# Reordering the SyncEngine's loads and stores of expert blocks in the routed-expert phase of a raw-Bass ViT layer

A Trainium2 kernel in raw Bass, reviewed for correctness before it was run.

## The reference

~~~python
import numpy as np
import jax
import jax.numpy as jnp
def _softmax(x, axis=-1):
    return jax.nn.softmax(x, axis=axis)
def _gelu(x):
    return jax.nn.gelu(x, approximate=True)
def _silu(x):
    return jax.nn.silu(x)
def _sigmoid(x):
    return jax.nn.sigmoid(x)
def _layernorm(x, axis=-1, eps=1e-05):
    m = jnp.mean(x, axis=axis, keepdims=True)
    v = jnp.var(x, axis=axis, keepdims=True)
    return (x - m) / jnp.sqrt(v + eps)
def _scatter_add(tgt, idx, src, axis=0):
    return tgt.at[idx].add(src)
def _segment_sum(src, seg, n):
    return jax.ops.segment_sum(src, seg, n)
kernel_name = 'mk_vit_tower_d1_tok_img1024_r4_26cbeb'
def setup_inputs(seed: int=0):
    np.random.seed(seed)
    _w = jnp.asarray
    def _rec_inputs():
        import jax
        import jax.numpy as jnp
        _rk = jax.random.key(seed)
        x = -0.00016672 + 0.999947 * jax.random.normal(jax.random.fold_in(_rk, 1), (32, 3, 112, 112), jnp.float32)
        return x
    x = _rec_inputs()
    def _L0_tok_setup():
        import jax, jax.numpy as jnp
        import numpy as np
        IMG = 96
        P = 16
        C = 3
        D = 256
        B = 64
        key = jax.random.key(seed)
        kx, kw, kb = jax.random.split(key, 3)
        fan_in = C * P * P
        bound = 1.0 / np.sqrt(fan_in)
        x = jax.random.normal(kx, (B, C, IMG, IMG), dtype=jnp.float32)
        W = jax.random.uniform(kw, (D, fan_in), dtype=jnp.float32, minval=-bound, maxval=bound)
        b = jax.random.uniform(kb, (D,), dtype=jnp.float32, minval=-bound, maxval=bound)
        return {'x': x, 'W': W, 'b': b}
    _L0_tok_all = _L0_tok_setup()
    _L0_tok_in = {k: v for k, v in _L0_tok_all.items() if k in ('W', 'b')}
    del _L0_tok_all
    def _L0_attn_setup():
        import jax, jax.numpy as jnp
        import numpy as np
        import math
        N_EMBD = 256
        N_HEAD = 16
        HEAD_DIM = N_EMBD // N_HEAD // 2
        DEPTH = 1
        LAMBDA_INIT = 0.8 - 0.6 * math.exp(-0.3 * (DEPTH - 1))
        EPS = 1e-05
        key = jax.random.key(seed)
        ks = jax.random.split(key, 8)
        B, T, C = (4, 256, N_EMBD)
        x = jax.random.normal(ks[0], (B, T, C), dtype=jnp.float32)
        w_attn = jax.random.normal(ks[1], (C, 3 * C), dtype=jnp.float32) * (1.0 / math.sqrt(C))
        w_proj = jax.random.normal(ks[2], (C, C), dtype=jnp.float32) * (1.0 / math.sqrt(C))
        lambda_q1 = jax.random.normal(ks[3], (HEAD_DIM,), dtype=jnp.float32) * 0.1
        lambda_q2 = jax.random.normal(ks[4], (HEAD_DIM,), dtype=jnp.float32) * 0.1
        lambda_k1 = jax.random.normal(ks[5], (HEAD_DIM,), dtype=jnp.float32) * 0.1
        lambda_k2 = jax.random.normal(ks[6], (HEAD_DIM,), dtype=jnp.float32) * 0.1
        gamma = jnp.ones((2 * HEAD_DIM,), dtype=jnp.float32)
        return {'x': x, 'w_attn': w_attn, 'w_proj': w_proj, 'lambda_q1': lambda_q1, 'lambda_q2': lambda_q2, 'lambda_k1': lambda_k1, 'lambda_k2': lambda_k2, 'gamma': gamma}
    _L0_attn_all = _L0_attn_setup()
    _L0_attn_in = {k: v for k, v in _L0_attn_all.items() if k in ('w_attn', 'w_proj', 'lambda_q1', 'lambda_q2', 'lambda_k1', 'lambda_k2', 'gamma')}
    del _L0_attn_all
    def _L0_ffn_setup():
        import jax, jax.numpy as jnp
        import numpy as np
        DIM = 256
        MOE_HID = 128
        SHARED_HID = 512
        N_EXPERTS = 16
        TOP_K = 2
        NORM_TOPK_PROB = True
        key = jax.random.key(seed)
        ks = jax.random.split(key, 9)
        s = 0.02
        x = jax.random.normal(ks[0], (2, 256, DIM), dtype=jnp.float32)
        Wg = jax.random.normal(ks[1], (N_EXPERTS, DIM), dtype=jnp.float32) * s
        We_gate = jax.random.normal(ks[2], (N_EXPERTS, MOE_HID, DIM), dtype=jnp.float32) * s
        We_up = jax.random.normal(ks[3], (N_EXPERTS, MOE_HID, DIM), dtype=jnp.float32) * s
        We_down = jax.random.normal(ks[4], (N_EXPERTS, DIM, MOE_HID), dtype=jnp.float32) * s
        Ws_gate = jax.random.normal(ks[5], (SHARED_HID, DIM), dtype=jnp.float32) * s
        Ws_up = jax.random.normal(ks[6], (SHARED_HID, DIM), dtype=jnp.float32) * s
        Ws_down = jax.random.normal(ks[7], (DIM, SHARED_HID), dtype=jnp.float32) * s
        Wsg = jax.random.normal(ks[8], (1, DIM), dtype=jnp.float32) * s
        return {'x': x, 'Wg': Wg, 'We_gate': We_gate, 'We_up': We_up, 'We_down': We_down, 'Ws_gate': Ws_gate, 'Ws_up': Ws_up, 'Ws_down': Ws_down, 'Wsg': Wsg}
    _L0_ffn_all = _L0_ffn_setup()
    _L0_ffn_in = {k: v for k, v in _L0_ffn_all.items() if k in ('Wg', 'We_gate', 'We_up', 'We_down', 'Ws_gate', 'Ws_up', 'Ws_down', 'Wsg')}
    del _L0_ffn_all
    return {'x': x, 'L0_tok_W': _L0_tok_in['W'], 'L0_tok_b': _L0_tok_in['b'], 'L0_attn_w_attn': _L0_attn_in['w_attn'], 'L0_attn_w_proj': _L0_attn_in['w_proj'], 'L0_attn_lambda_q1': _L0_attn_in['lambda_q1'], 'L0_attn_lambda_q2': _L0_attn_in['lambda_q2'], 'L0_attn_lambda_k1': _L0_attn_in['lambda_k1'], 'L0_attn_lambda_k2': _L0_attn_in['lambda_k2'], 'L0_attn_gamma': _L0_attn_in['gamma'], 'L0_ffn_Wg': _L0_ffn_in['Wg'], 'L0_ffn_We_gate': _L0_ffn_in['We_gate'], 'L0_ffn_We_up': _L0_ffn_in['We_up'], 'L0_ffn_We_down': _L0_ffn_in['We_down'], 'L0_ffn_Ws_gate': _L0_ffn_in['Ws_gate'], 'L0_ffn_Ws_up': _L0_ffn_in['Ws_up'], 'L0_ffn_Ws_down': _L0_ffn_in['Ws_down'], 'L0_ffn_Wsg': _L0_ffn_in['Wsg']}
def reference(x, L0_tok_W, L0_tok_b, L0_attn_w_attn, L0_attn_w_proj, L0_attn_lambda_q1, L0_attn_lambda_q2, L0_attn_lambda_k1, L0_attn_lambda_k2, L0_attn_gamma, L0_ffn_Wg, L0_ffn_We_gate, L0_ffn_We_up, L0_ffn_We_down, L0_ffn_Ws_gate, L0_ffn_Ws_up, L0_ffn_Ws_down, L0_ffn_Wsg):
    import jax
    import jax.numpy as jnp
    def _L0_tok_ref(x, W, b):
        import jax, jax.numpy as jnp
        import numpy as np
        IMG = 96
        P = 16
        C = 3
        D = 256
        B = 64
        Bsz, Cc, H, Wd = x.shape
        gh, gw = (H // P, Wd // P)
        patches = x.reshape(Bsz, Cc, gh, P, gw, P).transpose(0, 2, 4, 1, 3, 5)
        patches = patches.reshape(Bsz, gh * gw, Cc * P * P)
        return jnp.einsum('bnf,df->bnd', patches, W) + b
    def _L0_attn_ref(x, w_attn, w_proj, lambda_q1, lambda_q2, lambda_k1, lambda_k2, gamma):
        import jax, jax.numpy as jnp
        import numpy as np
        import math
        N_EMBD = 256
        N_HEAD = 16
        HEAD_DIM = N_EMBD // N_HEAD // 2
        DEPTH = 1
        LAMBDA_INIT = 0.8 - 0.6 * math.exp(-0.3 * (DEPTH - 1))
        EPS = 1e-05
        B, T, C = x.shape
        H, hd = (N_HEAD, HEAD_DIM)
        qkv = x @ w_attn
        q, k, v = jnp.split(qkv, 3, axis=-1)
        q = q.reshape(B, T, 2 * H, hd).transpose(0, 2, 1, 3)
        k = k.reshape(B, T, 2 * H, hd).transpose(0, 2, 1, 3)
        v = v.reshape(B, T, H, 2 * hd).transpose(0, 2, 1, 3)
        q = q * hd ** (-0.5)
        att = jnp.einsum('bhtd,bhsd->bhts', q, k) * (1.0 / math.sqrt(hd))
        causal = jnp.tril(jnp.ones((T, T), dtype=bool))
        att = jnp.where(causal, att, -jnp.inf)
        att = jax.nn.softmax(att, axis=-1)
        lam1 = jnp.exp(jnp.sum(lambda_q1 * lambda_k1))
        lam2 = jnp.exp(jnp.sum(lambda_q2 * lambda_k2))
        lambda_full = lam1 - lam2 + LAMBDA_INIT
        att = att.reshape(B, H, 2, T, T)
        att = att[:, :, 0] - lambda_full * att[:, :, 1]
        out = jnp.einsum('bhts,bhsd->bhtd', att, v)
        rms = jax.lax.rsqrt(jnp.mean(out * out, axis=-1, keepdims=True) + EPS)
        out = out * rms * gamma
        out = (1.0 - LAMBDA_INIT) * out
        out = out.transpose(0, 2, 1, 3).reshape(B, T, C)
        return out @ w_proj
    def _L0_ffn_ref(x, Wg, We_gate, We_up, We_down, Ws_gate, Ws_up, Ws_down, Wsg):
        import jax, jax.numpy as jnp
        import numpy as np
        DIM = 256
        MOE_HID = 128
        SHARED_HID = 512
        N_EXPERTS = 16
        TOP_K = 2
        NORM_TOPK_PROB = True
        B, S, D = x.shape
        xt = x.reshape(-1, D)
        gates = jax.nn.softmax(xt @ Wg.T, axis=-1)
        scores, inds = jax.lax.top_k(gates, TOP_K)
        if NORM_TOPK_PROB:
            scores = scores / jnp.sum(scores, axis=-1, keepdims=True)
        g = jnp.einsum('td,ehd->teh', xt, We_gate)
        u = jnp.einsum('td,ehd->teh', xt, We_up)
        h = jax.nn.silu(g) * u
        y_all = jnp.einsum('teh,edh->ted', h, We_down)
        y_sel = jnp.take_along_axis(y_all, inds[:, :, None], axis=1)
        y = jnp.sum(y_sel * scores[:, :, None], axis=1)
        shared = jax.nn.silu(xt @ Ws_gate.T) * (xt @ Ws_up.T) @ Ws_down.T
        y = y + jax.nn.sigmoid(xt @ Wsg.T) * shared
        return y.reshape(B, S, D)
    h = _L0_tok_ref(x, L0_tok_W, L0_tok_b)
    h = h + _L0_attn_ref(_layernorm(h, axis=-1), L0_attn_w_attn, L0_attn_w_proj, L0_attn_lambda_q1, L0_attn_lambda_q2, L0_attn_lambda_k1, L0_attn_lambda_k2, L0_attn_gamma)
    h = h + _L0_ffn_ref(_layernorm(h, axis=-1), L0_ffn_Wg, L0_ffn_We_gate, L0_ffn_We_up, L0_ffn_We_down, L0_ffn_Ws_gate, L0_ffn_Ws_up, L0_ffn_Ws_down, L0_ffn_Wsg)
    return h
_drawn_inputs = setup_inputs
def setup_inputs(seed=0):
    import zlib
    import numpy as np
    out = dict(_drawn_inputs(seed))
    spreads = {'L0_attn_gamma': (1.0, 0.2)}
    factors = {'L0_attn_lambda_q1': 3.704,
     'L0_attn_lambda_q2': 6.018,
     'L0_attn_lambda_k1': 7.092,
     'L0_ffn_Wg': 6.968,
     'L0_ffn_We_gate': 6.686,
     'L0_ffn_We_up': 6.469,
     'L0_ffn_We_down': 6.463,
     'L0_ffn_Ws_gate': 4.851,
     'L0_ffn_Ws_up': 4.825,
     'L0_ffn_Ws_down': 4.817,
     'L0_ffn_Wsg': 8.0}
    for name, (base, spread) in spreads.items():
        noise = np.random.default_rng([zlib.crc32(name.encode()), seed]).standard_normal(out[name].shape)
        drawn = base * np.exp(spread * noise) if base else spread * noise
        out[name] = jnp.asarray(drawn.astype(out[name].dtype))
    for name, factor in factors.items():
        out[name] = (out[name] * factor).astype(out[name].dtype)
    return out
~~~

## The kernel before

This version deadlocked:

~~~text
DeadlockException: Deadlock detected!
simulate(): machine quiescent with 6 timeline(s) still parked — deadlock:
  core 0 I-1855: parked on SemWait { wait: SyncWait { sync_type: semaphore, id: 213, ant_name: Some("b_turned"), wait_mode: sem_ge_imm, wait_value: Some(4), wait_reg: None }, receive_overhead_ns: 4 }
  core 0 I-3920: parked on SemWait { wait: SyncWait { sync_type: semaphore, id: 214, ant_name: Some("b_hi"), wait_mode: sem_ge_imm, wait_value: Some(4), wait_reg: None }, receive_overhead_ns: 7 }
  core 0 I-3922: parked on DeviceAcquire { device: Engine { engine: DVE, component: WAIT_STAGE }, role: OTHER, parts: DeviceParts { mask: 65535, mode: 0 } }
  core 0 I-6722: parked on SemWait { wait: SyncWait { sync_type: semaphore, id: 212, ant_name: Some("bx_in1"), wait_mode: sem_ge_imm, wait_value: Some(32), wait_reg: None }, receive_overhead_ns: 12 }
  core 0 I-7242: parked on SemWait { wait: SyncWait { sync_type: semaphore, id: 223, ant_name: Some("b_ykept"), wait_mode: sem_ge_reg, wait_value: None, wait_reg: Some("SP_tmp_680") }, receive_overhead_ns: 0 }
  core 0 I-926: parked on SemWait { wait: SyncWait { sync_type: semaphore, id: 224, ant_name: Some("by_out0"), wait_mode: sem_ge_imm, wait_value: Some(320), wait_reg: None }, receive_overhead_ns: 8 }
  Core 0: ACT waits for PE, PE waits for SP, SP waits for ACT.
  The program has branches, so an instruction said to be still to come may never run.
[cut]
~~~

Parts that the change does not touch are left out, as marked.

~~~python
from contextlib import ExitStack
import concourse.bass as bass
from concourse import mybir
F32 = mybir.dt.float32
F32R = mybir.dt.float32r
BF16 = mybir.dt.bfloat16
I32 = mybir.dt.int32
U32 = mybir.dt.uint32
ALU = mybir.AluOpType
ACT = mybir.ActivationFunctionType
AX = mybir.AxisListType
IMAGES, S, D, PIX = 32, 49, 256, 768
TOK = IMAGES * S
TT = 2 * S
NT = TOK // TT
KP = PIX // 128
KD = D // 128
HP = 8
VW = 34
SLOT = 64
PARTS = 6
QPART = (0, 0, 1, 1, 0, 2)
KPART = (0, 1, 0, 1, 2, 0)
CHUNK = 4 * S
NCHUNK = TOK // CHUNK
E, TOPK, HID, SH_HID = 16, 2, 128, 512
BLK = 128
NBLK = (TOK * TOPK + E * (BLK - 1)) // BLK
SH = 8 * S
NSH = TOK // SH
SB = SH_HID // 128
EGU = E * KD * 2 * HID
WE = EGU + E * D
SGU = SB * KD * 2 * HID
WSH = SGU + SB * D
STG = 1024
EPS = 1e-5
LAMBDA_INIT = 0.8 - 0.6
BIG = -1e30
C_ID = 0
C_UP = C_ID + 128
C_ONE = C_UP + 128
C_SEL = C_ONE + 128
C_MASK = C_SEL + 128
C_RESET = C_MASK + S
C_IOTA = C_RESET + E * NT
C_BLK = C_IOTA + E
C_END = C_BLK + NBLK
def constants():
    import numpy as np
    c = np.zeros((128, C_END), np.float32)
    p = np.arange(128)
# ... lines 53 to 58 left out
    c[:, C_IOTA:C_IOTA + E] = np.arange(E)
    c[:, C_BLK:C_BLK + NBLK] = np.arange(NBLK)
    return c
def build(nc, xt, wt, tb, wa, wp, gam, lam, wg, we, wsh, cst, out):
    ctx = ExitStack()
    with ctx:
        V, A, T, G, SP = nc.vector, nc.scalar, nc.tensor, nc.gpsimd, nc.sync
        def sem(name):
            return ctx.enter_context(nc.semaphore(name))
        def bc(ap, shape):
            return ap.broadcast_to(shape)
        slots_x = nc.dram_tensor("slots_x", (NBLK * BLK, D), F32, kind="Internal").ap()
        slots_y = nc.dram_tensor("slots_y", (NBLK * BLK, D), F32, kind="Internal").ap()
        h2_dram = nc.dram_tensor("h2_dram", (TOK, D), F32, kind="Internal").ap()
        acc_dram = nc.dram_tensor("acc_dram", (TOK, D), F32, kind="Internal").ap()
        def keep(name, shape, dt=F32):
            return ctx.enter_context(nc.sbuf_tensor(name, shape, dt))
# ... lines 76 to 85 left out
        sig = keep("sig", [TT, NT])
        eid = keep("eid", [1, NBLK], I32)
        one_bf = keep("one_bf", [128, 128], BF16)
        up_bf = keep("up_bf", [128, 128], BF16)
        early = ExitStack()
        def ea(name, shape, dt=F32):
            return early.enter_context(nc.sbuf_tensor(name, shape, dt))
# ... lines 93 to 120 left out
        def fa(name, shape, dt=F32):
            return first.enter_context(nc.sbuf_tensor(name, shape, dt))
# ... lines 123 to 138 left out
        PT = [ea(f"PT{n}", [TT, 4, 128]) for n in range(2)]
# ... lines 140 to 167 left out
        def la(name, shape, dt=F32):
            return ctx.enter_context(nc.sbuf_tensor(name, shape, dt))
# ... lines 170 to 174 left out
        def ma(name, shape, dt=F32):
            return middle.enter_context(nc.sbuf_tensor(name, shape, dt))
# ... lines 177 to 181 left out
        with nc.sbuf_tensor("ecmp", [1, NBLK, E], F32) as ecmp:
# ... lines 183 to 200 left out
        slotr = ma("slotr", [TT, TOPK, NT])
        esum = ma("esum", [1, NBLK])
        dl = ma("dl", [TT, NT])
        ed = ma("ed", [TT, NT])
# ... lines 205 to 220 left out
        bank = [ctx.enter_context(nc.psum_tensor(f"bank{n}", [128, 512], F32)) for n in range(8)]
# ... lines 222 to 240 left out
        qk_made, part0, rest1, part1, part2 = (sem(n) for n in ("qk_made", "part0", "rest1", "part1", "part2"))
        stacked = [sem(f"stacked{n}") for n in range(2)]
        vx_in = [sem(f"vx_in{n}") for n in range(4)]
        scored, maxed, centred, turned, exped, weighed = (
            sem(n) for n in ("scored", "maxed", "centred", "turned", "exped", "weighed"))
        rz_done, on_done, att_done = sem("rz_done"), sem("on_done"), sem("att_done")
        sq_done, ms_done, ms2_done, ln_done, r0_done = (
            sem(n) for n in ("sq_done", "ms_done", "ms2_done", "ln_done", "r0_done"))
        newton = sem("newton")
        ao_done, ao_turned, aT_hi, aT_lo, projected = (
            sem(n) for n in ("ao_done", "ao_turned", "aT_hi", "aT_lo", "projected"))
        h2_done, st2_done, mv2_done, ve2_done, ln2_done, q0_done = (
            sem(n) for n in ("h2_done", "st2_done", "mv2_done", "ve2_done", "ln2_done", "q0_done"))
        hn2_kept = sem("hn2_kept")
        newton2, hn2_done, hn2_turned, h2T_done, h2T_hi, h2T_lo = (
            sem(n) for n in ("newton2", "hn2_done", "hn2_turned", "h2T_done", "h2T_hi", "h2T_lo"))
        gated, logit_done = sem("gated"), sem("logit_done")
        h2_out = [sem(f"h2_out{n}") for n in range(2)]
        gate_diff, slots_known, eids_known, weights_known, routing = (
            sem(n) for n in ("gate_diff", "slots_known", "eids_known", "weights_known", "routing"))
        chosen = sem("chosen")
        counted, e_exp = sem("counted"), sem("e_exp")
        scattered = sem("scattered")
        stg_in = [sem(f"stg_in{n}") for n in range(3)]
        w_hi, w_lo = sem("w_hi"), sem("w_lo")
        sh_g, sh_u, sh_silu, sh_h, sh_hi, sh_lo, sh_y, sh_acc = (
            sem(n) for n in ("sh_g", "sh_u", "sh_silu", "sh_h", "sh_hi", "sh_lo", "sh_y", "sh_acc"))
        h2_in = [sem(f"h2_in{n}") for n in range(2)]
        acc_out = [sem(f"acc_out{n}") for n in range(2)]
        bx_in = [sem(f"bx_in{n}") for n in range(2)]
        b_turned, b_hi, b_lo, b_gu, b_silu, b_h, b_hturned, b_hhi, b_hlo, b_y, b_ykept = (
            sem("b_" + n) for n in ("turned", "hi", "lo", "gu", "silu", "h", "hturned", "hhi", "hlo", "y", "ykept"))
        by_out = [sem(f"by_out{n}") for n in range(2)]
        acc_in = [sem(f"acc_in{n}") for n in range(2)]
        y_in = [sem(f"y_in{n}") for n in range(2)]
        part_sum, fin_done = sem("part_sum"), sem("fin_done")
        fin_out = [sem(f"fin_out{n}") for n in range(2)]
        def need(eng, s, value):
            if isinstance(value, int) and value <= 0:
                return
            eng.wait_ge(s, value)
        NZ = NBLK * BLK // (128 * 5)
        assert NZ == NT // 2
        NW, NS = WE // STG, WSH // STG
        def blocks(eng, steps):
            def turn(b, par):
                for ahead, step in steps:
                    if isinstance(b, int) and not 0 <= b + ahead < NBLK:
                        continue
                    step(b + ahead, (par + ahead) % 2)
            for b in range(-1, 4):
                turn(b, b % 2)
            with eng.Fori(2, NBLK // 2 - 1) as t:
                turn(2 * t, 0)
                turn(2 * t + 1, 1)
            for b in range(NBLK - 2, NBLK + 2):
                turn(b, b % 2)
        POSTS = {0: [("P", -2)], 1: [("N", -2)], 2: [("G", -2), ("R", -1)], 3: [("A", -1)],
                 4: [("P", -1)], 5: [("N", -1)], 6: [("G", -1), ("R", 0)], 7: [("A", 0)]}
        def attention(eng, lag0=None, lag1=None, lag2=None, qk=None, post=None):
            def at(step, c, k, cc):
                if k < 0:
                    c, k, cc = c - 1, k + 8, 1 - cc
                if step and not (isinstance(c, int) and not 0 <= c < NCHUNK):
                    step(c, k, cc)
            def chunk(c, cc, last=False):
                for k in range(8):
                    at(lag0, c, k, cc)
                    at(lag1, c, k - 1, cc)
                    at(lag2, c, k - 2, cc)
                    if qk and k < 4 and not last:
                        qk(c + 1, k, 1 - cc)
                    for what, ahead in POSTS[k]:
                        tile = 2 * c + ahead
                        if post and not (isinstance(tile, int) and tile < 0):
                            post(what, tile, ahead % 2, c, k, last)
            chunk(0, 0)
            chunk(1, 1)
            with eng.Fori(1, NCHUNK // 2 - 1) as s:
                chunk(2 * s, 0)
                chunk(2 * s + 1, 1)
            chunk(NCHUNK - 2, 0)
            chunk(NCHUNK - 1, 1, last=True)
            at(lag1, NCHUNK - 1, 7, 1)
            at(lag2, NCHUNK - 1, 6, 1)
            at(lag2, NCHUNK - 1, 7, 1)
            if post:
                for what, tile in (("P", NT - 2), ("N", NT - 2), ("G", NT - 2), ("R", NT - 1), ("A", NT - 1),
                                   ("P", NT - 1), ("N", NT - 1), ("G", NT - 1)):
                    post(what, tile, tile % 2, NCHUNK - 1, 8, True)
        block = ctx.enter_context(nc.Block())
        @block.sync
        def _(sp):
            sp.dma_start(wraw[:], wt).then_inc(wt_in, 16)
            def row(value):
                return value if isinstance(value, int) else sp.snap(value)
            def load_x(i, b):
                r = row(i * 128)
                need(sp, x_lo, i - 1)
                need(sp, x_hi, i - 1)
                sp.dma_start(xr[b][:].rearrange("p k t -> p (k t)"), xt[bass.ds(r, 128), :]).then_inc(x_in[b], 16)
            load_x(0, 0)
            load_x(1, 1)
            sp.dma_start(cs[:], cst).then_inc(cst_in, 16)
            sp.dma_start(bias[:], tb.broadcast_to([TT, D])).then_inc(small_in, 16)
            sp.dma_start(gam_sb[:], gam).then_inc(small_in, 16)
            sp.dma_start(lam_sb[:], lam.broadcast_to([128, 4, 8])).then_inc(small_in, 16)
            sp.dma_start(wg_sb[:], wg).then_inc(small_in, 16)
            with sp.Fori(1, NT // 2) as t:
                load_x(2 * t, 0)
                load_x(2 * t + 1, 1)
            sp.dma_start(war[:], wa).then_inc(wa_in, 16)
            sp.dma_start(wpr[:], wp).then_inc(wp_in, 16)
            def load_vx(n, c):
                tile = row(2 * c + n // 2)
                free = row(8 * c - 6 + 2 * n)
                sp.wait_ge(v_kept, NT)
                need(sp, weighed, free)
                r = 49 * (n % 2)
                for j in range(2):
                    sp.dma_start(vx[n][49 * j:49 * j + 49, j, :],
                                 vst[r:r + 49, bass.ds(tile, 1), :, :].rearrange("p a b c -> p (a b c)")).then_inc(vx_in[n], 16)
            def stack(c, cc):
                free = row(8 * (c - 1))
                for m in range(4):
                    dst = (Qs, Ks)[m // 2][cc]
                    jj = m % 2
                    made = row(4 * c + m + 1)
                    if m == 0:
                        need(sp, scored, free)
                    sp.wait_ge(part2, made)
                    sp.wait_ge(part1, made)
                    for r, part in enumerate((QPART, KPART)[m // 2]):
                        at_row = SLOT * jj + 8 * r
                        sp.dma_start(dst[at_row:at_row + 8, :, :], parts[:, m, part, :]).then_inc(stacked[cc], 16)
            sp.wait_ge(init_done, 1)
            stack(0, 0)
            for n in range(4):
                load_vx(n, 0)
            def chunk(c, cc, last=False):
                if not last:
                    stack(c + 1, 1 - cc)
                for p in range(2):
                    if not (isinstance(c, int) and c == 0):
                        store_h2(2 * c - 2 + p, p)
                    if not last:
                        load_vx(2 * p, c + 1)
                        load_vx(2 * p + 1, c + 1)
            def store_h2(pair, b):
                r = row(pair * TT)
                sp.wait_ge(h2_done, pair + 1)
                sp.dma_start(h2_dram[bass.ds(r, TT), :], h2[b][:]).then_inc(h2_out[b], 16)
            chunk(0, 0)
            chunk(1, 1)
            with sp.Fori(1, NCHUNK // 2 - 1) as s:
                chunk(2 * s, 0)
                chunk(2 * s + 1, 1)
            chunk(NCHUNK - 2, 0)
            chunk(NCHUNK - 1, 1, last=True)
            store_h2(NT - 2, 0)
            store_h2(NT - 1, 1)
            sp.wait_ge(logit_done, NT)
            for b in range(2):
                sp.wait_ge(h2_out[b], 16 * NT // 2)
            def stage(n, b, weights, at):
                at = row(at)
                need(sp, w_lo, n - 2)
                sp.dma_start(stg[b][:], weights[:, bass.ds(at, STG)]).then_inc(stg_in[b], 16)
            def load_h2r(t, b):
                r = row(t * TT)
                need(sp, sh_acc, t - 1)
                sp.dma_start(h2r[b][:], h2_dram[bass.ds(r, TT), :]).then_inc(h2_in[b], 16)
            def store_acc(t, b):
                r = row(t * TT)
                sp.wait_ge(sh_acc, t + 1)
                sp.dma_start(acc_dram[bass.ds(r, TT), :], acc[b][:]).then_inc(acc_out[b], 16)
            def shared(c, last=False):
                for j in range(NW // NSH):
                    n = NW // NSH * c + j
                    stage(NS + n, j, we, n * STG)
                for tt in range(4):
                    if not (last and tt >= 2):
                        load_h2r(4 * c + tt + 2, tt % 2)
                    store_acc(4 * c + tt, tt % 2)
            for n in range(NS):
                stage(n, n, wsh, n * STG)
            load_h2r(0, 0)
            load_h2r(1, 1)
            with sp.Fori(0, NSH - 1) as c:
                shared(c)
            shared(NSH - 1, last=True)
            def load_block(b, par):
                r = row(b * BLK)
                need(sp, b_turned, b - 1)
                sp.dma_start(bx[par][:], slots_x[bass.ds(r, BLK), :]).then_inc(bx_in[par], 16)
            def store_block(b, par):
                r = row(b * BLK)
                sp.wait_ge(b_ykept, b + 1)
                sp.dma_start(slots_y[bass.ds(r, BLK), :], by[par][:]).then_inc(by_out[par], 16)
            sp.wait_ge(scattered, 16 * TOPK * NT)
            load_block(0, 0)
            load_block(1, 1)
            with sp.Fori(0, NBLK // 2 - 1) as t:
                load_block(2 * t + 2, 0)
                store_block(2 * t, 0)
                load_block(2 * t + 3, 1)
                store_block(2 * t + 1, 1)
            store_block(NBLK - 2, 0)
            store_block(NBLK - 1, 1)
            def load_acc(t, par):
                r = row(t * TT)
                need(sp, part_sum, t - 1)
                sp.dma_start(h2r[par][:], acc_dram[bass.ds(r, TT), :]).then_inc(acc_in[par], 16)
            def store_out(t, par):
                r = row(t * TT)
                sp.wait_ge(fin_done, t + 1)
                sp.dma_start(out[bass.ds(r, TT), :], fin[par][:]).then_inc(fin_out[par], 16)
            for p in range(2):
                sp.wait_ge(acc_out[p], 16 * NT // 2)
            load_acc(0, 0)
            load_acc(1, 1)
            with sp.Fori(0, NT // 2 - 1) as t:
                load_acc(2 * t + 2, 0)
                store_out(2 * t, 0)
                load_acc(2 * t + 3, 1)
                store_out(2 * t + 1, 1)
            store_out(NT - 2, 0)
            store_out(NT - 1, 1)
            sp.wait_ge(fin_out[0], 16 * NT // 2)
            sp.wait_ge(fin_out[1], 16 * NT // 2)
        @block.gpsimd
        def _(pool):
            G.memset(zero[:], 0.0).then_inc(pool_init, 1)
            G.memset(eps[:], EPS).then_inc(pool_init, 1)
            for n in range(4):
                G.memset(vx[n][:], 0.0).then_inc(pool_init, 1)
            G.memset(vst[:], 1.0).then_inc(pool_init, 1)
            zx = slots_x.rearrange("(n p r) d -> n p (r d)", p=128, r=5)
            def norm_tile(tile, b):
                pool.wait_ge(att_done, 4 * tile + 4)
                need(pool, ms_done, tile)
                a = att[b][:].rearrange("p i h d -> p (i h) d")
                G.tensor_tensor(sq[:], a, a, ALU.mult).then_inc(sq_done, 1)
                pool.wait_ge(newton, 4 * tile + 4)
                need(pool, ao_turned, tile)
                G.tensor_tensor(ao[:].rearrange("p i h d -> p (i h) d"), a,
                                bc(rr[:].unsqueeze(2), [128, 2 * HP, 16]), ALU.mult).then_inc(ao_done, 1)
            pool.wait_ge(pool_init, 7)
            with pool.Fori(0, NZ) as t:
                G.dma_start(zx[bass.ds(t, 1)].rearrange("a p n -> (a p) n"), zero[:]).then_inc(zeroed, 16)
                norm_tile(2 * t, 0)
                norm_tile(2 * t + 1, 1)
            pool.wait_ge(slots_known, 1)
            pool.wait_ge(zeroed, 16 * NZ)
            for k in range(TOPK):
                for i in range(NT):
                    G.indirect_dma_start(out=slots_x, out_offset=bass.IndirectOffsetOnAxis(ap=slot_u[:, k, i:i + 1], axis=0),
                                         in_=hn2[:, i, :], in_offset=None).then_inc(scattered, 16)
            for p in range(2):
                pool.wait_ge(by_out[p], 16 * NBLK // 2)
            for i in range(NT):
                if i >= 2:
                    pool.wait_ge(fin_done, i - 1)
                for k, y in enumerate((y1, y2)):
                    G.indirect_dma_start(out=y[i % 2][:], out_offset=None, in_=slots_y,
                                         in_offset=bass.IndirectOffsetOnAxis(ap=slot_u[:, k, i:i + 1], axis=0)).then_inc(y_in[i % 2], 16)
        @block.scalar
        def _(act):
            act.wait_ge(wt_in, 16)
            A.activation(wt_h[:].rearrange("p k n -> p (k n)"), wraw[:], ACT.Copy).then_inc(wt_hi, 1)
            def split_x(i, b):
                act.wait_ge(x_in[b], 8 * i + 16 - 8 * b)
                need(act, embedded, i - 1)
                A.activation(x_h[b][:], xr[b][:], ACT.Copy).then_inc(x_hi, 1)
            split_x(0, 0)
            split_x(1, 1)
            with act.Fori(1, NT // 2) as t:
                split_x(2 * t, 0)
                split_x(2 * t + 1, 1)
            act.wait_ge(wa_in, 16)
            A.activation(wa_h[:], war[:], ACT.Copy).then_inc(wa_hi, 1)
            act.wait_ge(lam_b, 1)
            A.activation(laml[:], lam2[:], ACT.Exp).then_inc(lam_c, 1)
            act.wait_ge(stat_done, NT)
            act.wait_ge(pool_init, 2)
            A.activation(sd1[:], mv1[:, :, 1], ACT.Sqrt, bias=eps[0:TT, :]).then_inc(sd_done, 1)
            def keep_hT(i, b):
                act.wait_ge(hn_turned, i + 1)
                A.activation(hT_h[:, :, bass.ds(i * TT, TT)],
                             bank[4 + b][:, 0:KD * TT].rearrange("p (k t) -> p k t", k=KD), ACT.Copy).then_inc(hT_hi, 1)
            with act.Fori(0, NT // 2) as t:
                keep_hT(2 * t, 0)
                keep_hT(2 * t + 1, 1)
            act.wait_ge(wp_g, 1)
            A.activation(wp_h[:], wpg[:], ACT.Copy).then_inc(wp_hi, 1)
            def qk(c, m, cc):
                act.wait_ge(qk_made, 4 * c + m + 1)
                need(act, stacked[1 - cc], 192 * (c + cc))
                A.activation(parts[:, m, 0, :], bank[6 + m % 2][:, 0:CHUNK], ACT.Copy,
                             scale=0.125 if m < 2 else 1.0).then_inc(part0, 1)
                act.wait_ge(rest1, 4 * c + m + 1)
                A.activation(parts[:, m, 1, :], rest[m % 2][:], ACT.Copy).then_inc(part1, 1)
            for m in range(4):
                qk(0, m, 0)
            act.wait_ge(pool_init, 7)
            for i in range(NT):
                act.wait_ge(v_made, i + 1)
                A.activation(vst[:, i, :, 0:32], bank[4 + i % 2][0:TT, 0:D].rearrange("p (h n) -> p h n", h=HP),
                             ACT.Copy).then_inc(v_kept, 1)
            def exp_half(c, k, cc):
                u, b = 8 * c + k, k % 2
                act.wait_ge(turned, u + 1)
                need(act, weighed, u - 1)
                A.activation(PT[b][:].rearrange("p a t -> p (a t)"), bank[2 + b][0:TT, :], ACT.Exp).then_inc(exped, 1)
            def post(what, tile, b, c, k, last):
                if what == "R":
                    act.wait_ge(ms2_done, tile + 1)
                    A.activation(lnr[:], ms2[:], ACT.Ln).then_inc(ln_done, 1)
                    act.wait_ge(ln_done, tile + 1)
                    need(act, newton, 4 * tile)
                    A.activation(r0[:], lnr[:], ACT.Exp, scale=-0.5).then_inc(r0_done, 1)
                elif what == "A":
                    act.wait_ge(ao_turned, tile + 1)
                    need(act, projected, tile)
                    A.activation(aT_h[:], bank[6][:, 0:256].rearrange("p (i j t) -> p j i t", i=2, j=2)[:, :, :, 0:S],
                                 ACT.Copy).then_inc(aT_hi, 1)
                elif what == "P":
                    act.wait_ge(ve2_done, tile + 1)
                    A.activation(ln2[:], ve2[:], ACT.Ln).then_inc(ln2_done, 1)
                    act.wait_ge(ln2_done, tile + 1)
                    need(act, newton2, 4 * tile)
                    A.activation(q0[:], ln2[:], ACT.Exp, scale=-0.5).then_inc(q0_done, 1)
                elif what == "N":
                    act.wait_ge(hn2_done, tile + 1)
                    A.activation(hn2[:, bass.ds(tile, 1), :].rearrange("p a n -> p (a n)"), hn2w[b][:], ACT.Copy).then_inc(hn2_kept, 1)
                    act.wait_ge(hn2_turned, tile + 1)
                    need(act, h2T_lo, tile)
                    need(act, gated, tile)
                    A.activation(h2T[:].rearrange("p k t -> p (k t)"), bank[6][:, 0:KD * TT], ACT.Copy).then_inc(h2T_done, 1)
            attention(act, lag1=exp_half, qk=qk, post=post)
            act.wait_ge(gate_diff, 1)
            A.activation(ed[:], dl[:], ACT.Exp).then_inc(e_exp, 1)
            A.activation(ez[:], logits[:, :, E], ACT.Exp, scale=-1.0).then_inc(e_exp, 1)
            def split_hi(n, b, dst):
                act.wait_ge(stg_in[b], 16 * ((n - b) // 3 + 1) if isinstance(n, int) else 16 * (n + 1))
                A.activation(dst, stg[b][:], ACT.Copy).then_inc(w_hi, 1)
            for n in range(NS):
                split_hi(n, n, wsh_h[:, n * STG:(n + 1) * STG])
            with act.Fori(0, NSH) as c:
                for b in range(SB):
                    u = SB * c + b
                    act.wait_ge(sh_g, u + 1)
                    act.wait_ge(sh_h, u)
                    A.activation(sgl[:], bank[(2 * b) % 4][:, 0:SH], ACT.Silu).then_inc(sh_silu, 1)
                    act.wait_ge(sh_h, u + 1)
                    act.wait_ge(sh_y, 4 * c)
                    A.activation(hs_h[:, b, :], hs[:], ACT.Copy).then_inc(sh_hi, 1)
                    if b < NW // NSH:
                        act.wait_ge(stg_in[b], 16 * c + 32)
                        A.activation(we_h[:, bass.ds((NW // NSH * c + b) * STG, STG)], stg[b][:], ACT.Copy).then_inc(w_hi, 1)
            def block_hi(b, par):
                act.wait_ge(b_turned, b + 1)
                need(act, b_gu, b - 1)
                A.activation(bxT_h[par][:].rearrange("p k t -> p (k t)"), bank[par][:, 0:D], ACT.Copy).then_inc(b_hi, 1)
            def block_silu(b, par):
                act.wait_ge(b_gu, b + 1)
                need(act, b_h, b - 1)
                A.activation(bsg[par][:], bank[2 + par][:, 0:HID], ACT.Silu).then_inc(b_silu, 1)
            def block_hhi(b, par):
                act.wait_ge(b_hturned, b + 1)
                need(act, b_y, b - 1)
                A.activation(bhT_h[par][:], bank[4 + par][:, 0:BLK], ACT.Copy).then_inc(b_hhi, 1)
            def block_keep(b, par):
                act.wait_ge(b_y, b + 1)
                need(act, by_out[par], 8 * b - 8 * par)
                A.activation(by[par][:], bank[6 + par][:, 0:D], ACT.Copy).then_inc(b_ykept, 1)
            blocks(act, [(1, block_hi), (0, block_silu), (-1, block_hhi), (-2, block_keep)])
        @block.vector
        def _(dve):
            dve.wait_ge(wt_hi, 1)
            V.tensor_tensor(wt_l[:].rearrange("p k n -> p (k n)"), wraw[:],
                            wt_h[:].rearrange("p k n -> p (k n)").bitcast(F32), ALU.subtract).then_inc(wt_lo, 1)
            def split_x(i, b):
                dve.wait_ge(x_hi, i + 1)
                need(dve, embedded, i - 1)
                V.tensor_tensor(x_l[b][:], xr[b][:], x_h[b][:].bitcast(F32), ALU.subtract).then_inc(x_lo, 1)
            def embed_out(i, b):
                dve.wait_ge(embedded, i + 1)
                V.tensor_tensor(h[:, bass.ds(i, 1), :].rearrange("p a n -> p (a n)"), bank[6 + b][0:TT, 0:D], bias[:], ALU.add).then_inc(h_done, 1)
                dve.wait_ge(small_in, 64)
                dve.wait_ge(h_done, i + 1)
                V.bn_stats(st1[:, b, :], h[:, bass.ds(i, 1), :].rearrange("p a n -> p (a n)")).then_inc(h_stats, 1)
                dve.wait_ge(small_in, 64)
                dve.wait_ge(h_stats, i + 1)
                V.bn_aggr(mvb[:, b, :], st1[:, b, :]).then_inc(h_aggr, 1)
                dve.wait_ge(h_aggr, i + 1)
                V.tensor_copy(mv1[:, bass.ds(i, 1), :].rearrange("p a n -> p (a n)"), mvb[:, b, :]).then_inc(stat_done, 1)
            split_x(0, 0)
            dve.wait_ge(small_in, 64)
            with dve.Fori(0, NT // 2 - 1) as t:
                split_x(2 * t + 1, 1)
                embed_out(2 * t, 0)
                split_x(2 * t + 2, 0)
                embed_out(2 * t + 1, 1)
            split_x(NT - 1, 1)
            embed_out(NT - 2, 0)
            embed_out(NT - 1, 1)
            dve.wait_ge(wa_hi, 1)
            V.tensor_tensor(wa_l[:], war[:], wa_h[:].bitcast(F32), ALU.subtract).then_inc(wa_lo, 1)
# ... lines 650 to 676 left out
            norm(0, 0)
            with dve.Fori(0, NT // 2 - 1) as t:
                norm(2 * t + 1, 1)
                keep_lo(2 * t, 0)
# ... lines 681 to 706 left out
            def epilogue(c, k, cc):
                u, b, tile, tb_, img = 8 * c + k, k % 2, 2 * c + k // 4, k // 4, k // 2 % 2
                O = bank[4 + b][:, 0:4 * 2 * VW].rearrange("p (m n) -> p m n", n=VW)
# ... lines 710 to 809 left out
            V.tensor_copy(slot_u[:], slotr[:]).then_inc(slots_known, 1)
            link(V.tensor_tensor(ecmp[:], bc(cumb[0:1, :].unsqueeze(1), [1, NBLK, E]),
                                 bc(cs[0:1, C_BLK:C_BLK + NBLK].unsqueeze(2), [1, NBLK, E]), ALU.is_le))
            link(V.tensor_reduce(esum[:], ecmp[:], AX.X, ALU.add))
            V.tensor_scalar(eid[:], esum[:], float(E - 1), None, ALU.min).then_inc(eids_known, 1)
# ... lines 815 to 824 left out
            dve.wait_ge(weights_known, 2)
            with dve.Fori(0, NSH) as c:
                for b in range(SB):
                    u = SB * c + b
# ... lines 829 to 869 left out
            combine(1, 1)
            with dve.Fori(1, NT // 2) as t:
                combine(2 * t, 0)
                combine(2 * t + 1, 1)
        @block.tensor
        def _(pe):
# ... lines 876 to 888 left out
            embed(1, 1)
            with pe.Fori(1, NT // 2) as t:
                embed(2 * t, 0)
                embed(2 * t + 1, 1)
# ... lines 893 to 900 left out
            turn_hn(1, 1)
            with pe.Fori(1, NT // 2) as t:
                turn_hn(2 * t, 0)
                turn_hn(2 * t + 1, 1)
# ... lines 905 to 989 left out
            pe.wait_ge(w_lo, NS)
            with pe.Fori(0, NSH) as c:
                tok = bass.ds(c * SH, SH)
                for b in range(SB):
# ... lines 994 to 1039 left out
def kernel(**inputs):
    import numpy as np
    import concourse.bacc as bacc
    from concourse import mybir as mb
    from concourse.bass_utils import run_bass_kernel_spmd
    a = {k: np.asarray(v) for k, v in inputs.items()}
    P_, G_ = 16, 7
# ... lines 1047 to 1054 left out
    arrays = {
# ... lines 1056 to 1060 left out
        "gam": np.tile(a["L0_attn_gamma"], HP).reshape(128, 1),
# ... lines 1062 to 1069 left out
    aps = [nc.dram_tensor(k, v.shape, mb.dt.from_np(v.dtype), kind="ExternalInput").ap() for k, v in arrays.items()]
    aps.append(nc.dram_tensor("out", (TOK, D), F32, kind="ExternalOutput").ap())
# ... lines 1072 to 1075 left out
~~~

## The change

The routed-expert phase streams 40 blocks of 128 rows through a software pipeline on TensorE, ScalarE and VectorE, in which the next block is turned while older blocks are still in their gate, down-projection and evacuation steps. SyncEngine feeds it from `slots_x` through two `bx` buffers and drains it through two `by` buffers to `slots_y`. The change issues four block loads before the first store, then alternates store b with load b+4, so that the load stream runs far enough ahead of the stores for the pipeline's depth. The last four stores follow the loop.

~~~diff
--- before.py
+++ after.py
@@ -437,17 +437,17 @@
                 r = row(b * BLK)
                 sp.wait_ge(b_ykept, b + 1)
                 sp.dma_start(slots_y[bass.ds(r, BLK), :], by[par][:]).then_inc(by_out[par], 16)
             sp.wait_ge(scattered, 16 * TOPK * NT)
-            load_block(0, 0)
-            load_block(1, 1)
-            with sp.Fori(0, NBLK // 2 - 1) as t:
-                load_block(2 * t + 2, 0)
+            for b in range(4):
+                load_block(b, b % 2)
+            with sp.Fori(0, NBLK // 2 - 2) as t:
                 store_block(2 * t, 0)
-                load_block(2 * t + 3, 1)
+                load_block(2 * t + 4, 0)
                 store_block(2 * t + 1, 1)
-            store_block(NBLK - 2, 0)
-            store_block(NBLK - 1, 1)
+                load_block(2 * t + 5, 1)
+            for b in range(NBLK - 4, NBLK):
+                store_block(b, b % 2)
             def load_acc(t, par):
                 r = row(t * TT)
                 need(sp, part_sum, t - 1)
                 sp.dma_start(h2r[par][:], acc_dram[bass.ds(r, TT), :]).then_inc(acc_in[par], 16)
~~~

## The check

The check is the build for the chip, then a run in the instruction-level simulator with its race detector on. The run must end, and the outputs must be finite and agree with the reference within bounds. The ways it can end:

A. it passes
B. a data race: two accesses to the same memory (SBUF, PSUM or DRAM) that nothing orders, a PSUM bank conflict among them
C. a semaphore race: a wait that different increments can meet, or an increment or clear that is not ordered with a wait and can change what the wait sees
D. deadlock or hang: instructions wait on each other for ever, whether the build finds the cycle, the simulator stops, or the run times out
E. NaN or inf turns up in an output or on the way
F. wrong values: finite, but they differ from the reference by more than the check allows
G. a read of memory that was never written or still holds another tile's data, or an access out of bounds
H. the build refuses the kernel: no space, an operand or instruction that the hardware rules do not allow, or a check of the builder such as low-precision accumulation
I. the chip stops the program with an error

## The review, before the run

**Constants.** TOK = 1568 and NT = 16. NBLK = (3136 + 2032) // 128 = 40.

**Why the old order hung.** ScalarE runs `[(1, block_hi), (0, block_silu), (-1, block_hhi), (-2, block_keep)]`. In turn 2 it does hi(3), silu(2), hhi(1), keep(0). The first store needs `b_ykept >= 1`, so it needs hi(3), and therefore load 3. The old order put store 0 before load 3. The parked waits agree: `bx_in1 >= 32`, `b_turned >= 4`, `b_hi >= 4`, and SP on `b_ykept`.

**The new order against the pipeline.** keep(b) follows hi(b+3), so store b may only stand behind loads up to b+3.
- Store 0 comes after loads 0..3.
- Store 2t comes after loads up to 2t+3, and store 2t+1 after loads up to 2t+4. Both meet the bound exactly.
- Load 2t+4 waits for `b_turned >= 2t+3`, that is, block 2t+2. TensorE turns it before keep(2t) can run, so the wait adds no cycle.
- In the prologue, loads 2 and 3 wait for `b_turned` 1 and 2. These need only loads 0 and 1.

**Trip counts.** `Fori(0, NBLK // 2 - 2)` is 18 trips. Loads reach 2·17+5 = 39 and stores reach 35. The tail stores 36..39. Each parity has 20 loads and 20 stores, so each `by_out` ends at 320, which is what GpSimd waits for (`16 * NBLK // 2`). The largest row range is 4992..5119, inside the tensor. keep(36) needs hi(39), and load 39 is already issued.

**bx reuse and its semaphore.** Load b waits for `b_turned >= b-1`, so block b-2 has been read. TensorE's turn of b-2 must itself have waited for that load. Two loads of one parity are therefore never in flight on the same `bx_in`. That meets the Trainium skill's DMA page, which asks for one semaphore per in-flight slot. Loading four blocks early does not need four buffers, since loads 2 and 3 still carry the guard.

**by reuse.** `need(act, by_out[par], 8 * b - 8 * par)` gives 16 for blocks 2 and 3, and 32 for blocks 4 and 5. That is exactly the earlier stores of that parity. Store b-2 precedes this point in SP's stream and depends on nothing later.

**Other ScalarE guards.**
- `bxT_h` is freed by `b_gu >= b-1`, `bsg` by `b_h >= b-1`, and `bhT_h` by `b_y >= b-1`. Each names block b-2 and was satisfied in an earlier turn.
- `blocks` covers turns -1..3, 4..37 and 38..41. Each step sees blocks 0..39 once, with the right parity.

**DRAM ordering.** Loads of `slots_x` follow `scattered >= 512`, which is 32 scatters of 16. Scatters follow `zeroed`, and the zero fill covers 8·128·5 = 5120 rows. GpSimd gathers `slots_y` only after both `by_out` totals.

**Tail of the kernel.**
- `load_acc` follows both `acc_out` totals of 128, so `acc_dram` is complete and `h2r` is free.
- The order load 2t+2, store 2t, load 2t+3, store 2t+1 is safe if `combine` handles one tile at a time, as its visible calls suggest.
- Gathers reuse `y1` and `y2` behind `fin_done >= i-1`.

**Numerics.** The change alters no arithmetic. The high and low splits, zeroed pad rows and `eid` clamp are as before.

**Least trust.** The hidden TensorE and VectorE steps in the steady loop and in `combine` deserve the least trust. The old run stopped at turn 2, so `block_keep`, the `by` stores, the register-indexed turns and the final combine were not reached in it. Their visible counterparts on ScalarE are consistent. A missing guard on bank 6/7 or `fin` would appear only now.

Chances: A 0.70, B 0.09, C 0.03, D 0.05, E 0.02, F 0.07, G 0.02, H 0.01, I 0.01.

Forecast: A.

## The result

The version passed the check.

## Why

**The order of stores and loads decides the result, and the earlier run shows it.** Before the change, SyncEngine's first trip issued load 2, then `store_block(2 * t, 0)` for block 0, and only after that `load_block(2 * t + 3, 1)` for block 3. ScalarE's turn 2 has `block_hi` of block 3 first and `block_keep` of block 0 last.

Store 0 waited for `b_ykept` from `block_keep`. That stood behind `block_hi(3)`, parked on `b_turned` at 4. TensorE could not turn block 3, because `bx_in1` needed 32 and load 3 stood behind store 0. The message says the same: "ACT waits for PE, PE waits for SP, SP waits for ACT." The change alters only this stretch of SyncEngine, and the run then passes.

**The new lead is just enough.** `block_keep(b)` comes after `block_hi(b + 3)` on ScalarE, so store b must come after load b+3. Ahead of store 2t stand loads up to 2t+3: four from the prologue, two more per trip. Ahead of store 2t+1 stands load 2t+4. The tail stores 36 to 39 come after load 39.

**The loads' own waits close no new cycle.** Load b has `need(sp, b_turned, b - 1)`. When store 2t's wait is met, `block_hi(2t + 3)` has already seen `b_turned` at 2t+4, so load 2t+4, which asks for 2t+3, waits for nothing further. In the prologue, loads 2 and 3 ask for 1 and 2, which need only loads 0 and 1.

**Buffers stay two deep.** The same `need` keeps load b out of `bx[par]` until block b-2 is turned, although four loads are listed before the first store. For `by`, `need(act, by_out[par], 8 * b - 8 * par)` asks for 16 at blocks 2 and 3 and 32 at blocks 4 and 5, exactly the earlier stores of that parity.

**Counts close.** `Fori(0, NBLK // 2 - 2)` is 18 trips with NBLK = 40. Loads are 4 + 36 = 40 and stores 36 + 4 = 40. Each `by_out` reaches 20 · 16 = 320, GpSimd's `16 * NBLK // 2`.

**Slips that would have broken it (not run).**
- A prologue of three loads, with load b+3 after store b, puts store 0 before load 3 again and gives the old cycle.
- Nineteen trips with the new indices would load blocks 40 and 41, from row 5120 on, past the end of `slots_x`.
- Keeping the old tail, stores 38 and 39 alone, leaves each `by_out` at 288: `block_keep(38)` asks for 304, store 38 waits for `block_keep(38)`, and GpSimd waits for 320 for ever.
- `b - 2` in the load's `need` would let loads 2 and 3 overwrite `bx` before blocks 0 and 1 are known to be turned.

**What stays open.** The pass covers the whole program, but does not show which guard on the unprinted TensorE and VectorE lines carries its weight. It says nothing of speed, or of how close the outputs are to the bounds.

## On a chip

Nothing shown ran on a chip. The Trainium skill's PSUM page says that two engines in the same bank and quadrant at once raise an error and corrupt data, so the guards on `bank` that the simulator accepted must hold under the chip's own timing too.

## The review in hindsight

The review was right. The deciding step was to walk ScalarE's turn 2 as "hi(3), silu(2), hhi(1), keep(0)", derive the lead of three blocks from it, and match that to the parked waits of the old run. It then tested the lead in the prologue, for both stores of a trip and in the tail, and closed the counts at 18 trips, 40 loads and 320 per `by_out`.

One sentence is worded the wrong way: "store b may only stand behind loads up to b+3". That reads as an upper limit on the loads ahead of a store. The order requires a lower limit: load b+3 must already stand ahead of store b. The figures that follow use the right sense. The upper side rests on the loads' own `b_turned` waits, which the review did work out for load 2t+4 and for loads 2 and 3.

It rightly gave its least trust to the hidden TensorE and VectorE steps in the steady loop and in `combine`, which the deadlocked run had never reached. The pass answered that doubt for the run as a whole.

## What to carry to other kernels

When one engine both feeds a software pipeline and drains it, find in the consumer's order, for each output step, the latest input step that stands before it. The feeder must issue that load before it waits for that output, in the prologue, in every trip and in the tail. When loads are issued earlier without more buffers, check that each load still waits for the last reader of its slot, and that this wait does not depend on a store that now stands behind the load. After moving loads across a loop edge, recount trips, the largest index and every final semaphore total.
